# A change to a kernel

A Trainium2 kernel in raw Bass. Each change is traced through the code before it is run; then its result is given, and at the end why.

## The inputs

From the reference program:

~~~python
kernel_name = 'mk_gps_d1_gnn_r8_a1f707'
~~~

The reference program's inputs, by name, type and shape:

~~~text
x: float32 [1250, 512]
src: int32 [40000]
dst: int32 [40000]
edge_attr_20: float32 [40000, 20]
edge_attr_3: float32 [40000, 3]
edge_weight: float32 [40000]
L0_gnn_W_in2f_s: float32 [128, 128]
L0_gnn_W_in2f_v: float32 [128, 128]
L0_gnn_Wf1: float32 [20, 128]
L0_gnn_bf1: float32 [128]
L0_gnn_Wf2: float32 [128, 768]
L0_gnn_bf2: float32 [768]
L0_gnn_W1_s: float32 [256, 128]
L0_gnn_W1_v: float32 [256, 128]
L0_gnn_W2_s: float32 [128, 128]
L0_gnn_W2_v: float32 [128, 128]
L0_mix_Wq: float32 [512, 512]
L0_mix_bq: float32 [512]
L0_mix_Wk: float32 [512, 512]
L0_mix_bk: float32 [512]
L0_mix_Wv: float32 [512, 512]
L0_mix_bv: float32 [512]
L0_mix_Wo: float32 [512, 512]
L0_mix_bo: float32 [512]
L0_mix_gamma: float32 [512]
L0_mix_beta: float32 [512]
L0_ffn_router_w: float32 [8, 512]
L0_ffn_w_gate: float32 [8, 512, 1024]
L0_ffn_w_up: float32 [8, 512, 1024]
L0_ffn_w_down: float32 [8, 1024, 512]
~~~

## The kernel

This version passes the check below. Parts that the changes do not touch are left out, as marked.

~~~python
from contextlib import ExitStack
import concourse.bass as bass
from concourse import mybir
import numpy as np
F32 = mybir.dt.float32
BF16 = mybir.dt.bfloat16
I32 = mybir.dt.int32
U32 = mybir.dt.uint32
ALU = mybir.AluOpType
ACT = mybir.ActivationFunctionType
AX = mybir.AxisListType
P = 128
N, D = 1250, 512
NC_, CR = 10, 125
DJ = D // P
E = 40000
EP, EC = 125, 320
assert EP * EC == E
EF = E // P
# ... lines 20 to 28 left out
NG = -(-N // P)
# ... lines 30 to 55 left out
EX, HID = 8, 1024
# ... lines 57 to 69 left out
C_ID, C_TRI, C_IOTA = 0, P, 2 * P
# ... lines 71 to 74 left out
NKEEP = C_RANK + P
# ... lines 76 to 85 left out
def constants():
    c = np.zeros((P, NCONST), np.float32)
    c[:, C_ID:C_ID + P] = np.eye(P)
    c[:, C_TRI:C_TRI + P] = np.triu(np.ones((P, P)), 1)
# ... lines 90 to 117 left out
        self.eng, self.sem, self.n = eng, sem, 0
# ... lines 119 to 125 left out
def gps_layer(nc, t, out):
    ctx = ExitStack()
    with ctx:
        def sb(name, shape, dt=F32):
            return ctx.enter_context(nc.sbuf_tensor(name, shape, dt))
        def sem(name):
            return ctx.enter_context(nc.semaphore(name))
        table = nc.dram_tensor("node_table", (N, D), F32, kind="Internal").ap()
        edge_list = nc.dram_tensor("edge_list", (NT * P, RECW), F32, kind="Internal").ap()
        z_rows = nc.dram_tensor("z_rows", (N + P, D), F32, kind="Internal").ap()
        slot_list = nc.dram_tensor("slot_list", ((NBLK + 1) * BLK, 2), F32, kind="Internal").ap()
        acc = nc.dram_tensor("out_sums", (N + P, D), F32, kind="Internal").ap()
        psum = ctx.enter_context(nc.psum_tensor("psum", [P, 8 * 512], F32))
        bank = [psum[:, i * 512:(i + 1) * 512] for i in range(8)]
        const = sb("const", [P, NKEEP])
        ident = const[:, C_ID:C_ID + P]
        xrow = sb("xrow", [P, NC_, D])
# ... lines 143 to 156 left out
        bias = sb("bias", [P, D])
        wf2 = sb("wf2", [P, D])
        w_in = sb("w_in", [P, 2, P])
        w1 = sb("w1", [P, 4, P])
        w2 = sb("w2", [P, 2, P])
        routw = sb("routw", [P, DJ, EX])
        rout_v = sb("rout_v", [P, 3, EX])
        rout_s2, rout_v2 = sb("rout_s2", [P, EX]), sb("rout_v2", [P, 2, 3, EX])
        x_log = sb("x_log", [P, NC_, EX])
        passed, front_over, edges_over, w_scaled = sem("passed"), sem("front_over"), sem("edges_over"), sem("node_weights")
# ... lines 167 to 182 left out
        blocks = ctx.enter_context(ExitStack())
        block = blocks.enter_context(nc.Block())
        with ExitStack() as inner:
            def sbi(name, shape, dt=F32):
                return inner.enter_context(nc.sbuf_tensor(name, shape, dt))
# ... lines 188 to 226 left out
            ks = sbi("ks", [P, 2, D])
            x_space = sbi("x_space", [P, DJ * N + NC_ * D])
            xT = x_space[:, 0:DJ * N].rearrange("p (m n) -> p m n", m=DJ)
            xn = x_space[:, DJ * N:].rearrange("p (c d) -> p c d", c=NC_)
            wq, wk, wv, wo = (sbi(n, [P, DJ, D]) for n in ("wq", "wk", "wv", "wo"))
            rows = sbi("rows", [P, 5, D])
# ... lines 233 to 237 left out
            ke = spare[:, DJ * N:DJ * N + 2 * D].rearrange("p (a d) -> p a d", a=2)
            kt_ = sbi("kt_", [P, 2, D])
# ... lines 240 to 301 left out
            if True:
                @block.sync
                def _(sp):
                    flat = lambda n: t[n].rearrange("p t -> (p t)")
                    main = lambda n: flat(n)[0:P * EF].rearrange("(p t) -> p t", t=EF)
                    last = lambda n: flat(n)[P * EF:E].rearrange("(p t) -> p t", t=1)
# ... lines 308 to 310 left out
                    sp.dma_start(to_i[:ELAST, EF:EK], last("src")).then_inc(load_s, 16)
                    sp.dma_start(sconst[:], t["consts"][:, NKEEP:]).then_inc(load_c, 16)
                    sp.dma_start(const[:], t["consts"][:, 0:NKEEP]).then_inc(load_c, 16)
# ... lines 314 to 326 left out
                    sp.dma_start(from_i[:ELAST, EF:EK], last("dst")).then_inc(load_e, 16)
                    for c in range(NC_):
                        sp.dma_start(xrow[:CR, c, :], t["x"][c * CR:(c + 1) * CR, :]).then_inc(load_x, 16)
# ... lines 330 to 332 left out
                    for u in range(NQ):
# ... lines 334 to 338 left out
                        if u == KEYS_IN:
# ... lines 340 to 342 left out
                            for i, n in enumerate(("bk", "bv", "bo", "gamma", "beta")):
                                sp.dma_start(rows[:, i, :], t[n].to_broadcast([P, D])).then_inc(load_m, 16)
                        if u == ZEROS_OUT:
                            sp.wait_ge(quad_mm, u)
                            sp.dma_start(z_rows[N:N + P, :], zeros[:, 0:D]).then_inc(zeros_out, 16)
                            sp.dma_start(acc[N:N + P, :], zeros[:, 0:D]).then_inc(zeros_out, 16)
                            sp.wait_ge(dump_made, 1)
                            sp.dma_start(slot_list.rearrange("(p b) o -> p (b o)", p=P), dump[:].rearrange("p b o -> p (b o)")).then_inc(zeros_out, 16)
                        if u == QUERIES_IN:
# ... lines 352 to 355 left out
                            sp.dma_start(bias[:], t["bf2"].to_broadcast([P, D])).then_inc(load_w, 16)
                            sp.dma_start(wf2[:], t["wf2"]).then_inc(load_w, 16)
                            sp.dma_start(w1[:, 0:2, :], t["w1s"]).then_inc(load_w, 16)
                            sp.dma_start(w1[:, 2:4, :], t["w1v"]).then_inc(load_w, 16)
                            sp.dma_start(w2[:, 0, :], t["L0_gnn_W2_s"]).then_inc(load_w, 16)
                            sp.dma_start(w2[:, 1, :], t["L0_gnn_W2_v"]).then_inc(load_w, 16)
# ... lines 362 to 408 left out
                def _(pe):
# ... lines 410 to 432 left out
                    def turn_x(c):
# ... lines 434 to 438 left out
                        for j in range(DJ):
                            src = xn[:CR, c, 0:P] if j == 0 else xn[:CR, c, P + j - 1:D:3]
                            ins = nc.tensor.transpose(bank[c % 2][:, j * CR:(j + 1) * CR], src, const[:CR, C_ID:C_ID + CR])
# ... lines 442 to 471 left out
                    def kv_sums(c):
                        pe.wait_ge(v_rows, c + 1)
                        pe.wait_ge(ks_rows, c + 1)
                        for g in range(DJ):
                            ins = nc.tensor.matmul(bank[4 + g // 2][:, (g % 2) * 256:(g % 2) * 256 + P + 1], ks[:CR, c % 2, g * P:(g + 1) * P],
                                                   vs[:CR, c % 2, g, 0:P + 1], start=(c == 0 and g % 2 == 0), stop=(c == NC_ - 1),
                                                   skip_group_check=True)
# ... lines 479 to 502 left out
                    def turn_o(c):
# ... lines 504 to 508 left out
                        for j in range(DJ):
                            ins = nc.tensor.transpose(bank[2][:, j * CR:(j + 1) * CR], ao[:CR, c % 2, j * P:(j + 1) * P],
                                                      const[:CR, C_ID:C_ID + CR])
# ... lines 512 to 520 left out
                    def fold(n_):
                        pe.wait_ge(w_scaled, n_ + 1)
                        if n_ == 0:
                            for k, w in enumerate((w1[:, 2, :], w1[:, 3, :], w2[:, 0, :])):
                                nc.tensor.transpose(bank[4][:, k * P:(k + 1) * P], w, ident)
                            for j in range(DJ):
                                ins = nc.tensor.matmul(bank[5][:, 0:EX], const[:, C_ONE:C_ONE + P], routw[:, j, :], start=(j == 0), stop=(j == DJ - 1))
                        elif n_ == 1:
                            for a in range(2):
                                nc.tensor.matmul(bank[4][:, a * P:(a + 1) * P], w1T[:, a * P:(a + 1) * P], w2[:, 1, :], start=True, stop=True)
                            nc.tensor.matmul(bank[5][:, 0:2 * P], w2[:, 1, :], w1T, start=True, stop=True)
# ... lines 532 to 537 left out
                    def turn_final(c):
                        pe.wait_ge(x_final, c + 1)
                        pe.wait_ge(o_turned, min(c + 2, NC_))
                        for j in range(DJ):
                            ins = nc.tensor.transpose(bank[2][:, j * CR:(j + 1) * CR], xrow[:CR, c, j * P:(j + 1) * P], const[:CR, C_ID:C_ID + CR])
                        ins.then_inc(x_turned, 1)
                    def final_logits(c):
                        pe.wait_ge(x_cols, c + 1)
                        pe.wait_ge(o_norm, min(c + 3, NC_))
                        for j in range(DJ):
                            ins = nc.tensor.matmul(bank[0][:CR, 132 + c * EX:132 + (c + 1) * EX], xc[:, c % 2, j, :], routw[:, j, :],
                                                   start=(j == 0), stop=(j == DJ - 1), skip_group_check=True)
# ... lines 550 to 559 left out
                    nc.tensor.matmul(bank[MM][:, 328:328 + 3 * NB], const[:P // 2, C_ONE:C_ONE + P], diag[:].rearrange("p a b -> p (a b)"),
# ... lines 561 to 566 left out
                    for u in range(NQ):
# ... lines 568 to 573 left out
                        if u == SORT_AT + 1:
                            pe.wait_ge(ranked, 1)
                            nc.tensor.matmul(bank[MM][:, 0:3 * NB], const[:P // 2, C_ONE:C_ONE + P], sorted_[:].rearrange("p a b -> p (a b)"),
# ... lines 577 to 622 left out
                def _(act):
# ... lines 624 to 698 left out
                    nc.scalar.copy(tri_b[:], const[:, C_TRI:C_TRI + P])
# ... lines 700 to 737 left out
                def _(dve):
                    link = dve_chain.on(dve)
                    def weights_a(g):
# ... lines 741 to 747 left out
                        nc.vector.tensor_reduce(rn[:, g % 2, 0:n_], rsq[:, 0:n_], AX.X, ALU.add).then_inc(sq_done, 1)
# ... lines 749 to 758 left out
                    def equal(u):
                        iota = const[:, C_IOTA:C_IOTA + W].unsqueeze(1)
# ... lines 761 to 790 left out
                    def ranks():
                        h_ = P // 2
                        iota = const[:h_, C_IOTA:C_IOTA + NB]
                        own = const[:h_, C_TILE:C_TILE + 1]
# ... lines 795 to 797 left out
                        link(nc.vector.tensor_reduce(rank[:], beats[:], AX.X, ALU.add))
# ... lines 799 to 802 left out
                    def tables_a():
# ... lines 804 to 807 left out
                        link(nc.vector.tensor_reduce(ns[:], ng, AX.X, ALU.max))
# ... lines 809 to 816 left out
                        for j in range(SCOLS):
                            s = const[:, C_TILE + j:C_TILE + j + 1].to_broadcast([P, NG])
# ... lines 819 to 822 left out
                        link(nc.vector.tensor_reduce(tb[:, TS, :], past[:], AX.X, ALU.add))
                    def tables_b():
                        for j in range(SCOLS):
                            pick = inside[:, j, :].unsqueeze(1).to_broadcast([P, TS, NG])
                            link(nc.vector.tensor_tensor(spread[:], tile0[:].rearrange("p g j -> p j g"), pick, ALU.mult))
                            link(nc.vector.tensor_reduce(t_lo[:, j, :], spread[:], AX.X, ALU.add))
                            link(nc.vector.tensor_tensor(spread[:], tile1[:].rearrange("p g j -> p j g"), pick, ALU.mult))
                            link(nc.vector.tensor_reduce(t_hi[:, j, :], spread[:], AX.X, ALU.add))
                        s = const[:, C_TILE:C_TILE + SCOLS].unsqueeze(2).to_broadcast([P, SCOLS, TS])
# ... lines 832 to 837 left out
                    def constants_in(c):
                        dve.wait_ge(table_mm, NC_)
                        nc.vector.tensor_tensor(xn[:CR, c, :], xn[:CR, c, :], rows[:CR, 2, :], ALU.add).then_inc(added_in, 1)
                        nc.vector.tensor_tensor(xrow[:CR, c, :], xrow[:CR, c, :], rows[:CR, 4, :], ALU.add).then_inc(added_in, 1)
# ... lines 842 to 896 left out
                    def mixed(c):
# ... lines 898 to 901 left out
                        nc.vector.tensor_tensor(xrow[:CR, c, :], xrow[:CR, c, :], yy, ALU.add).then_inc(x_final, 1)
                    def keep_folded(n_):
                        dve.wait_ge(once_mm, TABLES + 1 + n_)
                        if n_ == 0:
                            nc.vector.tensor_copy(kt_[:, 0, 0:3 * P], bank[4][:, 0:3 * P])
                            for w, m in ((routw, DJ), (rout_v, 3)):
                                ins = nc.vector.scalar_tensor_tensor(w[:], bank[5][:, 0:EX].unsqueeze(1).to_broadcast([P, m, EX]), -1.0 / D, w[:], ALU.mult, ALU.add)
                        elif n_ == 1:
                            nc.vector.tensor_copy(w1[:, 2:4, :], bank[4][:, 0:2 * P].rearrange("p (a d) -> p a d", a=2))
                            nc.vector.tensor_copy(w12T, bank[5][:, 0:2 * P])
                            ins = nc.vector.tensor_copy(rout_s2[:], bank[5][:, 2 * P:2 * P + EX])
                        else:
                            ins = nc.vector.tensor_copy(rout_v2[:], bank[4][:, 0:6 * EX].rearrange("p (a i e) -> p a i e", a=2, i=3))
                        ins.then_inc(w_scaled, 1)
# ... lines 916 to 944 left out
                    for k, v in enumerate((nt, off, end)):
                        ins = nc.vector.tensor_scalar(diag[:, k, :], const[:P // 2, C_ID:C_ID + NB], v[:P // 2, 0:1], None, ALU.mult)
# ... lines 947 to 953 left out
                    link(nc.vector.tensor_reduce(tail[:], picked[:], AX.X, ALU.add))
# ... lines 955 to 962 left out
                    for u in range(1, NQ + 1):
# ... lines 964 to 981 left out
                        if u in STAT_AT:
                            if u == min(STAT_AT):
                                dve.wait_ge(load_x, 16 * NC_)
                            for c in STAT_AT[u]:
                                ins = nc.vector.bn_stats(stats[:CR, c, :], xrow[:CR, c, :])
# ... lines 987 to 994 left out
                        if u in NORM_AT:
                            dve.wait_ge(root_done, 1)
                            dve.wait_ge(zeroed, 16 * ZI)
                            for c in NORM_AT[u]:
                                nc.vector.tensor_scalar(xn[:CR, c, :], xrow[:CR, c, :], mv[:CR, c, 0:1], rstd[:CR, c:c + 1],
# ... lines 1000 to 1020 left out
                        if u == KV_END:
# ... lines 1022 to 1024 left out
                            nc.vector.tensor_scalar(w1[:, 0, :], w1[:, 0, :], Y0 * a, None, ALU.mult)
                            nc.vector.tensor_scalar(w1[:, 1, :], w1[:, 1, :], a / float(np.sqrt(3.0)), None, ALU.mult)
                            nc.vector.tensor_scalar(w1[:, 2, :], w1[:, 2, :], a, None, ALU.mult)
                            nc.vector.tensor_scalar(w1[:, 3, :], w1[:, 3, :], Y0 * a, None, ALU.mult)
                            nc.vector.tensor_scalar(w2[:], w2[:], b, None, ALU.mult).then_inc(w_scaled, 1)
# ... lines 1030 to 1040 left out
                            at_v.update(offsets(dve, OFFS_AT[u]))
                        if u - 1 in FOLD_AT:
                            keep_folded(FOLD_AT[u - 1])
                    dve.wait_ge(x_turned, 2 * NC_)
                    nc.vector.tensor_copy(x_log[:CR].rearrange("p c e -> p (c e)"), bank[0][:CR, 132:132 + NC_ * EX]).then_inc(front_over, 1)
        w_ctx = ctx.enter_context(ExitStack())
        halves = [w_ctx.enter_context(nc.sbuf_tensor(n_, [P, max(3 * DJ * HID, NG * 8 * P)], F32)) for n_ in ("shared0", "shared")]
        shared0, shared = halves
# ... lines 1049 to 1054 stand in the diff
        with ExitStack() as agg_ctx:
            agg = shared[:, 0:NG * 8 * P].rearrange("p (g c) -> p g c", g=NG)
            with ExitStack() as edge_ctx:
                def sbe(name, shape, dt=F32):
                    return edge_ctx.enter_context(nc.sbuf_tensor(name, shape, dt))
                NU = NS // TS
                G = 8
                LEAD = 3
                er = shared0[:, 0:NS * RECW].rearrange("p (u j r) -> p u j r", u=NU, j=TS)
                hT = sbe("hT", [P, 2, TS * P])
                gat = shared0[:, NS * RECW:NS * RECW + G * D].rearrange("p (g d) -> p g d", g=G)
# ... lines 1066 to 1074 left out
                if True:
                    @block.sync
                    def _(sp):
# ... lines 1078 to 1080 left out
                            return read_row(sp, scratch[0:1, :].bitcast(I32)[:, bass.ds(st * TS, TS)], 0, NT - 1)
                        def load(u, st, read):
                            tiles = numbers(st)
                            if read is not None:
                                wait_alone(sp, summed, read)
                            fetch(u, tiles)
                        def fetch(u, tiles):
                            for j in range(TS):
# ... lines 1089 to 1094 stand in the diff
                        for u in range(NU - 1):
                            fetch(u, ahead[u])
# ... lines 1097 to 1102 stand in the diff
                        def gather(k):
                            ix = er[:, k // TS, k % TS, RDST:RDST + 1].bitcast(U32)
                            nc.gpsimd.indirect_dma_start(out=gat[:, k % G, :], out_offset=None, in_=table,
                                                         in_offset=bass.IndirectOffsetOnAxis(ap=ix, axis=0)).then_inc(gathered[k % G], 16)
                        for k in range(G - 1):
                            if k % TS == 0:
                                pool.wait_ge(rec_in[k // TS], 16 * TS)
                            gather(k)
# ... lines 1111 to 1117 left out
                        with pool.Fori(0, n) as it:
# ... lines 1119 to 1121 left out
                    def _(act):
# ... lines 1123 to 1143 left out
                        def super_tiles(it, nu, last):
                            groups = read_row(act, st_group[:].rearrange("p i u -> p (i u)")[:, bass.ds(it * 8, nu)], 0, NG - 1)
                            for u in range(nu):
                                for j in range(TS):
                                    k = u * TS + j + LEAD
                                    if not last or k + TS < NE:
                                        seed(k, it * NS + (k + TS))
                                    if j == 1 and (not last or u + 2 < ENDS):
                                        copy_hidden(u, it * NU + (u + 2))
                                store_sums(it * NU + u, groups[u])
                        with act.Fori(0, n) as it:
# ... lines 1155 to 1157 left out
                    def _(dve):
                        n = n_passes(dve)
                        def messages(k, q, st, landed):
# ... lines 1161 to 1166 left out
                            nc.vector.tensor_tensor(m[:, 1:7, :].rearrange("p (a i) f -> p a i f", a=2),
                                                    g[:, P:D].rearrange("p (i f) -> p i f", i=3).unsqueeze(1).to_broadcast([P, 2, 3, P]),
# ... lines 1169 to 1178 left out
                        with dve.Fori(0, n) as it:
# ... lines 1180 to 1182 left out
                    def _(pe):
# ... lines 1184 to 1189 left out
                        def filters(k):
                            nc.tensor.matmul(WP[k % TS][:], hT[:, (k // TS) % 2, (k % TS) * P:(k % TS + 1) * P], wf2[:],
                                             start=False, stop=True, skip_group_check=True).then_inc(w_mm, 1)
                        def sums(u, st):
                            pe.wait_ge(made, st * (2 * TS) + 2 * TS)
                            pe.wait_ge(sums_read, st + 1)
                            for j in range(TS):
                                nc.tensor.matmul(SUMS[j * W:(j + 1) * W, 0:4 * P], er[:, u, j, RO:RO + W],
                                                 msg[:, (u % 2) * TS + j, 0:4, :].rearrange("p c f -> p (c f)"),
                                                 start=False, stop=True, skip_group_check=True)
                            for v in range(1, 4):
                                for j in range(TS):
                                    ins = nc.tensor.matmul(SUMS[j * W:(j + 1) * W, 4 * P:8 * P].rearrange("w (c f) -> w c f", f=P)[:, 0:v + 1:v, :],
                                                           er[:, u, j, RO + v * W:RO + (v + 1) * W],
                                                           msg[:, (u % 2) * TS + j, 3 + v:8:4 - v, :],
                                                           start=False, stop=(v == 3), skip_group_check=True)
# ... lines 1206 to 1222 left out
                        def super_tiles(it, nu, last):
                            for u in range(nu):
# ... lines 1225 to 1227 left out
                                if not last or u + 1 < nu:
# ... lines 1229 to 1232 left out
                                if not last or u + 2 < nu:
                                    turn_hidden((u + 2) % NU, st + 2, it * (16 * TS) + 16 * TS * (1 + (u + 2) // NU))
                                sums(u, st)
                        with pe.Fori(0, n) as it:
                            super_tiles(it, NU, False)
                        super_tiles(n, ENDS, True)
            aggT = agg_ctx.enter_context(nc.sbuf_tensor("aggT", [P, 8, NG * P], F32))
            agg_turned, placed_a, placed_b, placed_c, parted = (sem(n_) for n_ in (
                "sums_turned", "sums_placed_a", "sums_placed_b", "sums_placed_c", "groups_parted"))
            if True:
                def place_sums(copy, at, i, g, half_, done):
                    src = bank[i % 4 * 2 + half_][:].rearrange("p (c j w) -> p c w j", c=4, j=TS)
                    for j in range(TS):
                        ins = copy(aggT[:].rearrange("p c (w b) -> p c w b", b=NB)[:, half_ * 4:half_ * 4 + 4, :, bass.ds(at[g, j], 1)], src[:, :, :, j:j + 1])
# ... lines 1247 to 1293 left out
            with ExitStack() as node_ctx:
                def sbn(name, shape, dt=F32):
                    return node_ctx.enter_context(nc.sbuf_tensor(name, shape, dt))
                sT = sbn("sT", [P, N])
                z = sbn("z", [P, ZB - 2, D])
                z_at = [z[:, i, :] for i in range(ZB - 2)] + [bias[:], wf2[:]]
                s_r, s_l = scratch[:, 0:500], scratch[:, 500:1000]
                RT = [P, NC_, EX]
                lg2, t1, t2, mtot, pos, pos_2 = (scratch[:, 1000 + i * NC_ * EX:1000 + (i + 1) * NC_ * EX].rearrange("p (c e) -> p c e", c=NC_)
# ... lines 1303 to 1308 stand in the diff
                cnt_f, off_e = sbn("cnt_f", [P, EX]), sbn("off_e", [P, EX])
                start_f = sbn("start_f", [P, 2 * EX + 1])
                share = sbn("share", [P, EX + 1])
                runs = sbn("runs", [P, EX, 2])
                low, high = sbn("low", [P, EX]), sbn("high", [P, EX])
                tok = sbn("tok", [P, NC_], I32)
# ... lines 1315 to 1321 stand in the diff
                tok_in, acc_in = sem("tokens_loaded"), sem("residual_out")
                nvar, nroot = sem("node_var"), sem("node_root")
                REACH = [(n0 + nn) // CR for n0, nn in COLS]
                AT = 2
                if True:
                    @block.sync
                    def _(sp):
                        sp.dma_start(tok[:CR, :], t["token_cols"]).then_inc(tok_in, 16)
# ... lines 1330 to 1332 left out
                        for c in range(NC_):
                            sp.wait_ge(z_done, c + 1)
                            sp.dma_start(z_rows[c * CR:(c + 1) * CR, :], z_at[c % ZB][:CR, :]).then_inc(z_out[c % ZB], 16)
                        for u in range(ZB):
                            sp.wait_ge(z_out[u], 16 * len(range(u, NC_, ZB)))
                    @block.tensor
                    def _(pe):
                        def layer(k):
                            n0, nn = COLS[k]
                            nc.tensor.matmul(bank[k][:, 0:nn], w1[:, 0, :], aggT[:, 0, n0:n0 + nn], start=True, stop=False)
                            nc.tensor.matmul(bank[k][:, 0:nn], w1[:, 1, :], aggT[:, 4, n0:n0 + nn], start=False, stop=True).then_inc(n_mm, 1)
# ... lines 1344 to 1363 stand in the diff
                            rows_of(c)
# ... lines 1365 to 1371 stand in the diff
                        act.wait_ge(edges_over, 1)
                        def layer(k):
                            n0, nn = COLS[k]
                            act.wait_ge(n_mm, k + 1)
                            if k:
                                act.wait_ge(s_done, k)
                            l = s_l[:, 0:nn]
                            nc.scalar.activation(s_r[:, 0:nn], bank[k][:, 0:nn], ACT.Relu)
# ... lines 1380 to 1393 left out
                        def normalise(c):
# ... lines 1395 to 1397 left out
                            nc.scalar.activation(z_at[c % ZB][:CR, :], xrow[:CR, c, :], ACT.Identity, scale=rstd[:CR, c:c + 1],
                                                 bias=mneg[:CR, c:c + 1]).then_inc(z_done, 1)
# ... lines 1400 to 1409 left out
                    def _(dve):
                        link = dve_chain.on(dve)
                        nc.vector.memset(zero80[:], 0.0)
                        nc.vector.memset(before[:, 0:1], 0.0)
                        nc.vector.memset(start_f[:, 0:1], 0.0)
                        nc.vector.memset(share[:, 0:1], 0.0)
                        dve.wait_ge(tok_in, 16)
                        nc.vector.tensor_scalar(tok_2[:CR, :, 0], tok[:CR, :], 0xFFE0, None, ALU.bitwise_and)
                        link(nc.vector.tensor_scalar(tok_2[:CR, :, 1], tok[:CR, :], 0x1F, None, ALU.bitwise_and))
                        nc.vector.tensor_copy(tok_b[:CR], tok_2[:CR])
                        for k in range(2):
                            nc.vector.tensor_copy(pair[:CR, k, :, 0].bitcast(I32), tok[:CR, :])
                        def soft(k):
                            n0, nn = COLS[k]
# ... lines 1424 to 1445 stand in the diff
                            link(nc.vector.tensor_reduce(m[:CR, :], lg_, AX.X, ALU.max))
                            link(nc.vector.tensor_tensor(t1[:CR], lg_, m[:CR, :].unsqueeze(2).to_broadcast(R_), ALU.is_equal))
                            link(nc.vector.tensor_tensor(t2[:CR], t1[:CR], rev, ALU.mult))
# ... lines 1449 to 1459 stand in the diff
                        dve.wait_ge(p_mm2, 1)
                        link(nc.vector.tensor_tensor_scan(before[:, 1:], bank[5][:, 0:NC_ * EX], zero80[:], 0.0, ALU.add, ALU.max))
                        link(nc.vector.tensor_tensor(cnt_f[:], before[:, NC_:NC_ * EX + 1:NC_], before[:, 0:NC_ * EX:NC_], ALU.subtract))
                        link(nc.vector.tensor_scalar(cnt_i[:], cnt_f[:], 1.0, float(HALF - 1), ALU.max, ALU.add))
                        link(nc.vector.tensor_scalar(cnt_i[:], cnt_i[:], HALF.bit_length() - 1, None, ALU.arith_shift_right))
                        link(nc.vector.tensor_copy(cnt_f[:], cnt_i[:]))
                        link(nc.vector.tensor_tensor_scan(low[:], cnt_f[:], zero80[:, 0:EX], 0.0, ALU.add, ALU.max))
                        link(nc.vector.tensor_copy(cnt_i[:], low[:]))
# ... lines 1468 to 1472 left out
                        link(nc.vector.tensor_tensor(cnt_f[:], cnt_f[:], share[:, 1:], ALU.subtract))
                        link(nc.vector.tensor_scalar(runs[:, :, 0], cnt_f[:], 0.5, 1.0, ALU.mult, ALU.max))
                        link(nc.vector.tensor_tensor_scan(start_f[:, 1:], runs[:].rearrange("p e k -> p (e k)"), zero80[:, 0:2 * EX], 0.0, ALU.add, ALU.max))
                        nc.vector.tensor_copy(starts[:], start_f[0:1, :]).then_inc(routed, 1)
                        nc.vector.tensor_scalar(low[:], share[:, 0:EX], 1.0, None, ALU.subtract)
                        link(nc.vector.scalar_tensor_tensor(high[:], runs[:, :, 0], 2.0, share[:, 0:EX], ALU.mult, ALU.add))
                        nc.vector.tensor_scalar(high[:], high[:], 1.0, None, ALU.add)
# ... lines 1480 to 1486 stand in the diff
                        nc.vector.scalar_tensor_tensor(t1[:CR], pos[:CR], 1.0 / HALF, each(low[:CR, :]), ALU.mult, ALU.is_lt)
                        link(nc.vector.scalar_tensor_tensor(t2[:CR], pos[:CR], 1.0 / HALF, each(high[:CR, :]), ALU.mult, ALU.is_ge))
                        link(nc.vector.tensor_tensor(t2[:CR], t2[:CR], t1[:CR], ALU.subtract))
                        link(nc.vector.scalar_tensor_tensor(pos[:CR], t2[:CR], float(HALF), pos_2[:CR], ALU.mult, ALU.add))
                        link(nc.vector.tensor_tensor(prod[:CR], oh[:CR], pos[:CR].unsqueeze(1).to_broadcast([CR, 2, NC_, EX]), ALU.mult))
                        link(nc.vector.tensor_reduce(slot_f[:CR], prod[:CR], AX.X, ALU.add))
                        nc.vector.tensor_copy(slots[:CR], slot_f[:CR])
# ... lines 1494 to 1497 left out
        with ExitStack() as inner:
            def sbi(name, shape, dt=F32):
                return inner.enter_context(nc.sbuf_tensor(name, shape, dt))
# ... lines 1501 to 1506 left out
            zb = sbi("zb", [P, D])
            zT = sbi("zT", [P, DJ, BLK])
            zN = sbi("zN", [P, DJ, BLK])
            sg = sbi("sg", [P, 2, D])
            hid = sbi("hid", [P, 2, D])
            hidT = sbi("hidT", [P, HM, BLK])
            yo = sbi("yo", [P, D])
            yraw = sbi("yraw", [P, D])
            sums_in, last_to = sbi("sums_in", [P, D]), sbi("last_to", [P, 2])
# ... lines 1516 to 1523 left out
            if True:
# ... lines 1525 to 1530 left out
                def _(sp):
                    sp.wait_ge(z_in, 32)
                    sp.wait_ge(x2_done, NC_)
                    for c in range(NC_):
                        sp.dma_start(acc[c * CR:(c + 1) * CR, :], xrow[:CR, c, :]).then_inc(acc_in, 16)
                    sp.wait_ge(acc_in, 16 * NC_)
                    sp.wait_ge(routed, STARTS)
                    with sp.Fori(0, EX // 2 - 1) as e2:
# ... lines 1539 to 1548 left out
                def _(pool):
                    nb = n_blocks(pool)
# ... lines 1551 to 1565 left out
                    enter(0, 2)
                    for u in range(ZB):
                        pool.wait_ge(z_out[u], 16 * len(range(u, NC_, ZB)))
                    pool.wait_ge(ids_found, 1)
                    gather(first_ids[:, 0:1])
                    enter(2, 6)
                    pool.wait_ge(ids_found, 2)
                    pool.wait_ge(turned, 2)
# ... lines 1574 to 1580 stand in the diff
                        wait_alone(pool, y_out, b * 16 + (LISTED - 32))
                        pool.dma_start(to[:], slot_list[bass.ds(b * BLK - 2 * BLK, BLK), :]).then_inc(to_in, 16)
# ... lines 1583 to 1588 stand in the diff
                    wait_alone(pool, y_out, nb * 16 + (LISTED - 16))
                    nc.gpsimd.indirect_dma_start(out=sums_in[:], out_offset=None, in_=acc,
                                                 in_offset=bass.IndirectOffsetOnAxis(ap=last_to[:, 0:1].bitcast(U32), axis=0)).then_inc(last_in, 16)
                    wait_alone(pool, gated, nb + 1)
                    pool.wait_ge(stored, 16)
                    nc.gpsimd.indirect_dma_start(out=out, out_offset=bass.IndirectOffsetOnAxis(ap=last_to[:, 0:1].bitcast(U32), axis=0),
                                                 in_=yo[:], in_offset=None, bounds_check=N - 1, oob_is_err=False).then_inc(last_out, 16)
                    pool.wait_ge(last_out, 16)
                @block.tensor
                def _(pe):
# ... lines 1599 to 1609 left out
                    def run_blocks(first, end, parts):
                        with pe.Fori(first, end) as b:
                            def hidden(dest, w, h_):
                                for j in range(DJ):
                                    for lo, hi, u in parts:
                                        ins = nc.tensor.matmul(dest[lo:hi, :], zT[:, j, lo:hi], w[u][:, j, h_ * D:(h_ + 1) * D],
                                                               start=(j == 0), stop=(j == DJ - 1), skip_group_check=True)
# ... lines 1617 to 1622 left out
                            def down(m):
                                for lo, hi, u in parts:
                                    ins = nc.tensor.matmul(Y[lo:hi, :], hidT[:, m, lo:hi], wdown[u][:, m, :],
                                                           start=(m == 0), stop=(m == HM - 1), skip_group_check=True)
# ... lines 1627 to 1651 left out
                    with pe.Fori(0, EX // 2 - 1) as e2:
# ... lines 1653 to 1663 left out
                def _(act):
                    nb = n_blocks(act)
                    act.wait_ge(z_done, NC_)
# ... lines 1667 to 1676 left out
                    with act.Fori(1, nb) as b:
# ... lines 1678 to 1682 left out
                def _(dve):
                    nb = n_blocks(dve)
# ... lines 1685 to 1694 left out
                    def picks(n_):
                        for h_ in range(2):
                            c0, c1 = h_ * NC_ // 2, (h_ + 1) * NC_ // 2
                            R_ = [CR, c1 - c0, P]
                            nc.vector.tensor_tensor(pick[:CR, n_, c0:c1, :], const[:CR, C_RANK:C_RANK + P].unsqueeze(1).to_broadcast(R_),
# ... lines 1700 to 1711 left out
                        nc.vector.tensor_copy(first_ids[:, n_:n_ + 1], bank[5 + n_][:, 0:1]).then_inc(ids_found, 1)
                    read_ids(0)
                    picks(1)
                    read_ids(1)
                    dve.wait_ge(turned, 2)
                    nc.vector.tensor_copy(zT[:], Y[:].rearrange("p (j n) -> p j n", j=DJ)).then_inc(zt_done, 1)
                    def gate(b):
                        dve.wait_ge(y_bank, b + 2)
# ... lines 1720 to 1727 stand in the diff
                            dve.wait_ge(silu_done, b * 2 + (h_ + 1))
                            dve.wait_ge(gu_mm, b * 4 + (2 * h_ + 2))
                            ins = nc.vector.tensor_tensor(hid[:, h_, :], sg[:, h_, :], UP[h_][:], ALU.mult)
                            if h_ == 0:
                                ins.then_inc(hid_first, 1)
                                dve.wait_ge(hid_first, b + 1)
                                for i in range(BLK // W):
                                    for q in range(P // W):
                                        ins = nc.vector.transpose(hidT[q * W:(q + 1) * W, 0:DJ, i * W:(i + 1) * W],
                                                                  hid[i * W:(i + 1) * W, 0, :].rearrange("t (j p) -> t j p", j=DJ)[:, :, q * W:(q + 1) * W])
# ... lines 1738 to 1747 stand in the diff
                    nc.vector.scalar_tensor_tensor(yo[:], bank[4][:], last_to[:, 1:2], sums_in[:], ALU.mult, ALU.add).then_inc(gated, 1)
        blocks.close()
def _by_component(w):
    return np.ascontiguousarray(np.stack([w[:P]] + [w[P + i::3] for i in range(3)], axis=1))
def kernel(**inputs):
    import concourse.bacc as bacc
    from concourse.bass_utils import run_bass_kernel_spmd
# ... lines 1755 to 1758 left out
    four = lambda w: np.ascontiguousarray(np.stack([w[:, 0, :, 0], w[:, 1, :, 0], w[:, 1, :, 1], w[:, 0, :, 1]], axis=1).reshape(w.shape[0], D))
    host = {
# ... lines 1761 to 1768 left out
        "wo": np.ascontiguousarray(a["L0_mix_Wo"].reshape(DJ, P, D).transpose(1, 0, 2)),
        "bq": np.ascontiguousarray(a["L0_mix_bq"].reshape(DJ, P).T),
    }
    for n in ("bk", "bv", "bo", "gamma", "beta"):
        host[n] = a["L0_mix_" + n].reshape(1, D)
# ... lines 1774 to 1782 left out
    out = nc.dram_tensor("out_x", (N, D), F32, kind="ExternalOutput").ap()
# ... lines 1784 to 1786 left out
~~~

## The check

Each version is built for the chip and then run in the instruction-level simulator with its race detector on. The run must end, and the outputs must be finite and agree with the reference within bounds. A version can fail by a data race, a semaphore race, a deadlock, NaN or inf, wrong values, a read of memory that it has not written, or a refusal by the build. The simulator fills memory that was never written with NaN and refuses most reads of bytes that still belong to an earlier tile. The race detector takes semaphore waits and drains, with what follows from them, as order. Queue order serves between TensorE's matmuls and transposes, except in the row-tile case below; on another engine it does not order a compute instruction's write after an earlier compute instruction's read, whatever the distance. It also counts as data races, when nothing orders them, two engines on one PSUM bank and 32-partition quadrant, reads included; two matmuls from different row tiles of one tiling mode into one bank and quadrant; and two Pool instructions in which different Q7 cores both read or both write the same 16 partitions, the cores being counted from each operand's start partition. A wait on an engine's compute instruction covers its earlier compute instructions. Most reads of SBUF or PSUM bytes last written under another tensor's name are refused, padding included.

## Change 1, to the kernel above

~~~diff
--- before.py
+++ after.py
@@ -1049,6 +1049,8 @@
         wgate, wup, wdown = ([h_[:, i_ * DJ * HID:(i_ + 1) * DJ * HID].rearrange("p (j h) -> p j h", j=nj) for h_ in halves]
                              for i_, nj in enumerate((DJ, DJ, HM)))
         w_in_s = [sem(f"expert_loaded{u}") for u in range(2)]
+        joined = w_ctx.enter_context(nc.sbuf_tensor("joined", [P, 2, 3, P + EX], F32))
+        joined_s = sem("weights_joined")
         w_views = [(wgate, t["L0_ffn_w_gate"].rearrange("e (j p) h -> p (e j) h", p=P), DJ),
                    (wup, t["L0_ffn_w_up"].rearrange("e (j p) h -> p (e j) h", p=P), DJ),
                    (wdown, t["L0_ffn_w_down"].rearrange("e (m p) d -> p (e m) d", p=P), HM)]
@@ -1089,6 +1091,7 @@
                                 sp.dma_start(er[:, u, j, :], edge_list[bass.ds(tiles[j] * P, P), :]).then_inc(rec_in[u], 16)
                         ahead = [numbers(u) for u in range(NU - 1)]
                         sp.wait_ge(front_over, 1)
+                        sp.wait_ge(w_scaled, 4)
                         sp.wait_ge(zeroed, 16 * ZI)
                         for i in range(3):
                             sp.wait_ge(placed[i], 16 * sum(min(QC, EK - u * QC) for u in range(i, NQ, 3)))
@@ -1097,6 +1100,9 @@
                         with sp.Fori(0, n) as it:
                             for u in range(NU):
                                 load((u + NU - 1) % NU, it * NU + (u + NU - 1), it * NU + (u + 2))
+                        for i in range(3):
+                            sp.dma_start(joined[:, :, i, 0:P], w1[:, 2:4, :]).then_inc(joined_s, 16)
+                            sp.dma_start(joined[:, :, i, P:], rout_v2[:, :, i, :]).then_inc(joined_s, 16)
                     @block.gpsimd
                     def _(pool):
                         n = n_passes(pool)
@@ -1303,6 +1309,7 @@
                                           for i in range(6))
                 oh, prod = sbn("oh", [P, 2, NC_, EX]), sbn("prod", [P, 2, NC_, EX])
                 m1, m2, mx, dd, mneg = (sbn(n_, [P, NC_]) for n_ in ("m1", "m2", "mx", "dd", "mneg"))
+                v_log = sbn("v_log", [P, NC_, EX])
                 zero80 = sbn("zero80", [P, NC_ * EX])
                 before = sbn("before", [P, NC_ * EX + 1])
                 cnt_i = sbn("cnt_i", [P, EX], I32)
@@ -1315,7 +1322,7 @@
                 tok_2 = sbn("tok_2", [P, NC_, 2], I32)
                 n_mm, n_copied, s_soft, s_done = (sem(n_) for n_ in (
                     "node_mm", "node_soft_steps", "node_soft", "node_s_done"))
-                g_mm, x2_done, z_done, l_mm = (sem(n_) for n_ in ("gnn_mm", "x2_done", "z_done", "logits_mm"))
+                g_mm, x2_done, z_done = (sem(n_) for n_ in ("gnn_mm", "x2_done", "z_done"))
                 z_out, d_done, e_done, m_done, p_mm2 = (sem(n_) for n_ in (
                     "z_out", "gap_done", "gap_exp", "choices", "prefix_mm"))
                 z_out = [z_out] + [sem(f"z_out{i}") for i in range(1, ZB)]
@@ -1344,20 +1351,22 @@
                         def rows_of(c):
                             k = next(i for i, r in enumerate(REACH) if c < r)
                             cols = slice(c * CR, (c + 1) * CR)
-                            out_, log_ = bank[3 + c % 3][:CR, :], bank[6][:CR, c * EX:(c + 1) * EX]
+                            v_, s_ = bank[3 + c % 3][:CR, :], bank[6 + c % 2][:CR, 0:P]
                             if c >= 3:
                                 pe.wait_ge(x2_done, c - 2)
-                            for i in range(3):
+                            for i in (1, 2, 0):
                                 for a, ch in enumerate((5 + i, 1 + i)):
-                                    nc.tensor.matmul(out_[:, P + i:D:3], aggT[:, ch, cols], w1[:, 2 + a, :], start=(a == 0), stop=(a == 1), skip_group_check=True)
-                                    nc.tensor.matmul(log_, aggT[:, ch, cols], rout_v2[:, a, i, :], start=(i == 0 and a == 0), stop=False, skip_group_check=True)
+                                    nc.tensor.matmul(v_[:, i * (P + EX):(i + 1) * (P + EX)], aggT[:, ch, cols], joined[:, a, i, :],
+                                                     start=(a == 0), stop=(a == 1 and i > 0), skip_group_check=True)
                             pe.wait_ge(s_done, k + 1)
-                            nc.tensor.matmul(out_[:, 0:P], sT[:, cols], w2[:, 0, :], start=True, stop=True, skip_group_check=True).then_inc(g_mm, 1)
-                            nc.tensor.matmul(log_, sT[:, cols], rout_s2[:], start=False, stop=True, skip_group_check=True).then_inc(l_mm, 1)
+                            if c >= 2:
+                                pe.wait_ge(x2_done, c - 1)
+                            nc.tensor.matmul(v_[:, P:P + EX], sT[:, cols], rout_s2[:], start=False, stop=True, skip_group_check=True)
+                            nc.tensor.matmul(s_, sT[:, cols], w2[:, 0, :], start=True, stop=True, skip_group_check=True).then_inc(g_mm, 1)
                         pe.wait_ge(placed_a, NG)
                         pe.wait_ge(placed_b, NG - len(BY_ACT))
                         pe.wait_ge(placed_c, len(BY_ACT))
-                        pe.wait_ge(w_scaled, 4)
+                        pe.wait_ge(joined_s, 16 * 6)
                         for k in range(len(COLS)):
                             layer(k)
                         for c in range(NC_):
@@ -1365,7 +1374,7 @@
                         pe.wait_ge(m_done, 1)
                         by_e = mtot[:CR].rearrange("p c e -> p e c")
                         nc.tensor.matmul(bank[5][:, 0:NC_ * EX], const[:CR, C_ONE:C_ONE + P], by_e, start=True, stop=True).then_inc(p_mm2, 1)
-                        nc.tensor.matmul(bank[7][:CR, 0:NC_ * EX], const[:CR, C_TRI:C_TRI + CR], by_e, start=True, stop=True).then_inc(p_mm2, 1)
+                        nc.tensor.matmul(bank[0][:CR, 0:NC_ * EX], const[:CR, C_TRI:C_TRI + CR], by_e, start=True, stop=True).then_inc(p_mm2, 1)
                     @block.scalar
                     def _(act):
                         nc.scalar.preload_act_table_set("natural_log_exp_and_others")
@@ -1424,22 +1433,31 @@
                             dve.wait_ge(s_soft, k + 1)
                             nc.vector.scalar_tensor_tensor(sT[:, n0:n0 + nn], s_r[:, 0:nn], LOG2, s_l[:, 0:nn],
                                                            ALU.subtract, ALU.add).then_inc(s_done, 1)
+                        def parts(c):
+                            return bank[3 + c % 3][:CR, 0:3 * (P + EX)].rearrange("p (i d) -> p i d", i=3)
+                        def logits(c):
+                            dve.wait_ge(g_mm, c + 1)
+                            nc.vector.tensor_reduce(v_log[:CR, c, :], parts(c)[:, :, P:].rearrange("p i e -> p e i"), AX.X, ALU.add)
                         def residual(c):
-                            dve.wait_ge(g_mm, c + 1)
-                            nc.vector.tensor_tensor(xrow[:CR, c, :], xrow[:CR, c, :], bank[3 + c % 3][:CR, :], ALU.add).then_inc(x2_done, 1)
+                            nc.vector.tensor_tensor(xrow[:CR, c, 0:P], xrow[:CR, c, 0:P], bank[6 + c % 2][:CR, 0:P], ALU.add)
+                            of_v = xrow[:CR, c, P:].rearrange("p (d i) -> p d i", i=3)
+                            nc.vector.tensor_tensor(of_v, of_v, parts(c)[:, :, 0:P].rearrange("p i d -> p d i"), ALU.add).then_inc(x2_done, 1)
                             dve.wait_ge(x2_done, c + 1)
                             link(nc.vector.bn_stats(stats[:CR, c, :], xrow[:CR, c, :]))
                             link(nc.vector.bn_aggr(mv[:CR, c, :], stats[:CR, c, :]))
                             nc.vector.tensor_scalar(mneg[:CR, c:c + 1], mv[:CR, c, 0:1], -1.0, None, ALU.mult)
                             nc.vector.tensor_scalar(rstd[:CR, c:c + 1], mv[:CR, c, 1:2], EPS, None, ALU.add).then_inc(nvar, 1)
                         soft(0)
+                        logits(0)
                         residual(0)
                         soft(1)
-                        for c in range(1, NC_):
+                        for c in range(1, NC_ - 1):
+                            logits(c)
                             residual(c)
                             if c == AT + 1:
                                 soft(2)
-                        dve.wait_ge(l_mm, NC_)
+                        dve.wait_ge(g_mm, NC_)
+                        link(nc.vector.tensor_reduce(v_log[:CR, NC_ - 1, :], parts(NC_ - 1)[:, :, P:].rearrange("p i e -> p e i"), AX.X, ALU.add))
                         R_ = [CR, NC_, EX]
                         rev = const[:CR, C_REV:C_REV + EX].unsqueeze(1).to_broadcast(R_)
                         def first_max(lg_, m, k):
@@ -1449,11 +1467,12 @@
                             link(nc.vector.tensor_reduce(mx[:CR, :], t2[:CR], AX.X, ALU.max))
                             link(nc.vector.tensor_tensor(oh[:CR, k], t2[:CR], mx[:CR, :].unsqueeze(2).to_broadcast(R_), ALU.is_equal))
                         lg = prod[:CR, 0]
-                        link(nc.vector.tensor_tensor(lg, bank[6][:CR, 0:NC_ * EX].rearrange("p (c e) -> p c e", c=NC_), x_log[:CR], ALU.add))
+                        link(nc.vector.tensor_tensor(lg, v_log[:CR], x_log[:CR], ALU.add))
                         first_max(lg, m1, 0)
                         link(nc.vector.scalar_tensor_tensor(lg2[:CR], oh[:CR, 0], -BIG, lg, ALU.mult, ALU.add))
                         first_max(lg2[:CR], m2, 1)
                         nc.vector.tensor_tensor(mtot[:CR], oh[:CR, 0], oh[:CR, 1], ALU.add).then_inc(m_done, 1)
+                        residual(NC_ - 1)
                         link(nc.vector.tensor_tensor(dd[:CR], m2[:CR], m1[:CR], ALU.subtract))
                         dve.wait_ge(nroot, 3 * NC_)
                         nc.vector.tensor_tensor(dd[:CR], dd[:CR], rstd[:CR, :], ALU.mult).then_inc(d_done, 1)
@@ -1480,7 +1499,7 @@
                         nc.vector.scalar_tensor_tensor(off_e[:], share[:, 0:EX], -0.5, start_f[:, 0:2 * EX:2], ALU.mult, ALU.add)
                         dve.wait_ge(p_mm2, 2)
                         by_c = lambda a: a.rearrange("p (e c) -> p c e", c=NC_)
-                        link(nc.vector.tensor_tensor(pos[:CR], by_c(bank[7][:CR, 0:NC_ * EX]), by_c(before[:CR, 0:NC_ * EX]), ALU.add))
+                        link(nc.vector.tensor_tensor(pos[:CR], by_c(bank[0][:CR, 0:NC_ * EX]), by_c(before[:CR, 0:NC_ * EX]), ALU.add))
                         each = lambda a: a.unsqueeze(1).to_broadcast(R_)
                         link(nc.vector.tensor_tensor(pos[:CR], pos[:CR], each(before[:CR, 0:NC_ * EX:NC_]), ALU.subtract))
                         nc.vector.scalar_tensor_tensor(pos_2[:CR], each(off_e[:CR, :]), float(BLK), pos[:CR], ALU.mult, ALU.add)
@@ -1574,7 +1593,6 @@
                     gather(first_ids[:, 1:2])
                     enter(6, 2 * NC_)
                     pool.wait_ge(y_out, LISTED)
-                    pool.wait_ge(acc_in, 16 * NC_)
                     with pool.Fori(2, nb + 1) as b:
                         wait_alone(pool, turned, b + 1)
                         pool.dma_start(ids[:], slot_list[bass.ds(b * BLK, BLK), :]).then_inc(ids_in, 16)
@@ -1583,6 +1601,7 @@
                         wait_alone(pool, ids_in, b * 16 - 16)
                         gather(ids[:, 0:1])
                         wait_alone(pool, to_in, b * 16 - 16)
+                        pool.wait_ge(acc_in, 16 * NC_)
                         give(b)
                     pool.dma_start(last_to[:], slot_list[bass.ds(nb * BLK - BLK, BLK), :]).then_inc(to_in, 16)
                     wait_alone(pool, to_in, nb * 16)
@@ -1720,8 +1739,8 @@
                         dve.wait_ge(y_out, b * 16 + LISTED)
                         dve.wait_ge(to_in, b * 16 + 16)
                         nc.vector.tensor_scalar(yo[:], yraw[:], to[:, 1:2], None, ALU.mult).then_inc(gated, 1)
-                    def block_(b, last):
-                        if last is not None:
+                    def block_(b, last, first_given=False):
+                        if last is not None and not first_given:
                             gate(last)
                         dve.wait_ge(zt_done, b + 1)
                         for h_ in range(2):
@@ -1738,10 +1757,13 @@
                                 ins.then_inc(first_turned, 1)
                             else:
                                 ins.then_inc(hid_done, 1)
+                        if first_given:
+                            gate(last)
                         turn(b * 16 + 32)
                         copy_turned(b + 3)
                     block_(0, None)
-                    with dve.Fori(1, nb) as b:
+                    block_(1, 0, first_given=True)
+                    with dve.Fori(2, nb) as b:
                         block_(b, b - 1)
                     dve.wait_ge(last_in, 16)
                     dve.wait_ge(y_mm, nb)
~~~

### Trace

1. Hunks, in the diff's order:
 - `joined` [P,2,3,136] F32 (3264 B a partition) is added in `w_ctx`, and the semaphore `joined_s` beside it.
 - SP gains `wait_ge(w_scaled, 4)` before the edge loads.
 - SP gains six SBUF-to-SBUF DMAs into `joined` after its edge loop.
 - `v_log` [P,10,8] (320 B) is added. `l_mm` is dropped.
 - `rows_of` now uses `v_` in banks 3 to 5, 408 columns, and `s_` in bank 6 or 7. The order is i = 1, 2, 0. PE waits on `joined_s` 96 in place of `w_scaled` 4.
 - The second prefix matmul and its read move from bank 7 to bank 0.
 - DVE gains `logits` and a split `residual`, and `residual(9)` moves behind `m_done`.
 - Pool's `acc_in` wait moves into the loop, before `give(b)`.
 - DVE peels block 1 and runs `gate(0)` after `hid_done`.

2. Does `w_scaled` reach 4 without the new SP work? KV_END gives one. `keep_folded(0)`, `(1)` and `(2)` give one each. All are DVE increments in the front loop, before `front_over`, which SP already awaits. Value 4 therefore covers the copy into `w1[:, 2:4, :]` and the one into `rout_v2`, and it adds no cycle.

3. DMA shapes: `joined[:, :, i, 0:P]` is [P,2,128] and `w1[:, 2:4, :]` is [P,2,128]. `joined[:, :, i, P:]` is [P,2,8] and `rout_v2[:, :, i, :]` is [P,2,8]. Dim 0 carries the partitions and both ends are SBUF and F32. For i = 0, 1, 2 the destinations are disjoint and cover all 136 columns. Six DMAs of 16 give 96, which is exactly `16 * 6`. The Trainium skill's DMA page says only the full count means that all data landed. PE waits for the full total, so every byte is written under `joined` before the first matmul reads it.

4. Can the `joined` bytes still be in use by front tensors? SP has awaited `front_over`, `zeroed` and the `placed` sums, and has gone through its loop on `summed`, before the six DMAs. `w_ctx` outlives the later phases, so nothing later lies over the bytes. The full space total cannot be formed, since many allocations are left out.

5. Accumulation in `v_`, with c = 0 in bank 3:
 - i=1: a=0 with start writes columns 136:272 and a=1 adds.
 - i=2: start clears the whole bank's bits, but i=1 is already complete and its data stays. Columns 272:408 are then built.
 - i=0: start clears again, columns 0:136 are written, and a=1 adds with stop False.
 - `rout_s2` into 128:136 with start=False finds the bits set by i=0 and adds.
 Would the order 0, 1, 2 have lost this? Yes, since a later start would clear those bits. The order used avoids that. The `s_` start is in bank 6 or 7 and does not touch bank 3. The extent of 408 F32 is within 512.

6. Sum of parts: logits are the sum over i of columns P: of each part, the scalar term entering only at i=0. `parts(c)[:, :, P:]` rearranged to [CR,8,3] and reduced over X gives [CR,8]. For the vector part, column P+3d+i of `xrow` matches `of_v[d,i]`, added to part i, element d. Channels `5+i` with `w1[:,2]` and `1+i` with `w1[:,3]` are as before. The values agree with the old form.

7. Bank reuse. PE at c=3 waits `x2_done` 1, so `logits(0)` and `residual(0)` have read bank 3. At c=2, before `s_`, it waits `x2_done` 1, so bank 6 is free. At c=9 it waits 7 for bank 3 and 8 for bank 7. DVE reaches `residual(8)` inside `range(1, 9)`, needing only `g_mm` 9, so the stronger wait makes no cycle. For c=0 and 1, banks 6 and 7 were last read by `place_sums`, and PE has awaited `placed_a`, `placed_b` and `placed_c`. `g_mm` sits on the later `s_` matmul. The TensorE page states that matmuls complete in program order, so `g_mm` covers `v_` as well.

8. `soft(2)` still runs at c=3. The new wait at row c requires only `residual(c-2)`, which precedes DVE's need for row c, so its placement adds nothing to the `s_done` relation.

9. DVE hazards. `v_log` rows 0 to 8 are covered by each `wait_ge(x2_done, c + 1)`, since that instruction comes after `logits(c)`. Row 9 is linked. The first residual add and the second write disjoint `xrow` columns and both precede that wait, so `bn_stats` reads completed data. Each add has one PSUM and one SBUF tensor input, and the reduce has one PSUM input, so the operands are legal.

10. After `m_done`, PE writes bank 5 and bank 0 while DVE runs `residual(9)` on bank 3 and bank 7. Bank 5 last held c=8, read before `m_done`. Bank 0 held `layer(0)`. ACT's read of it precedes `s_soft`, which DVE awaited in `soft(0)`, so `m_done` orders it. Leaving the prefix in bank 7 would have collided, and the move avoids that. DVE reads bank 0 after `p_mm2` 2. Expert work depends on ids from `picks`, behind that read on DVE, and zT follows through `zt_done`. `residual(9)` gives `nvar` before DVE's `wait_ge(nroot, 3 * NC_)`, so ACT can finish.

11. Pool: before `give(b)`, trip b=2 touches `slot_list`, `ids`, `to` and `z_rows`, and not `acc`. The wait stands before `give(2)`. The last gather of `acc` follows the loop. Could the loop be empty? `runs` has a floor of 1 per expert, so nb is at least 8 and the loop runs. The same bound makes the peeled block 1 exist.

12. Gate peel. After `block_(0)`, `copy_turned(3)` has passed, so `turned` is 3. Pool b=2 needs `turned` 3 and `y_out` LISTED, then issues `to` (giving `to_in` 16) and the z gather. `gate(0)` needs `to_in` 16 and `y_bank` 2. Does Pool need `gated` earlier? The z gather precedes `give(2)`, so `turn(48)` behind `gate(0)` gets its data. No cycle shows. `block_(2)` then gates 1, a middle trip gates b-1, and the last gates nb-2. The tail adds the final one, so the total of `gated` is unchanged.

13. Does anything rely on `gate(0)` preceding `hid_done` of block 1? ACT's fill of `yraw` for block 1 must follow `gate(0)`'s read. If it waits on `gated`, it is safe. If it took the order only through `hid_done` and the down matmuls, the order is lost. The ACT lines 1667 to 1682 are left out, so this stays open. No printed line shows a fault, and with an explicit wait there is no cycle, since `gate(0)` comes directly behind `hid_done`.

14. Weighing: accumulation order, bank reuse, the DMA count and the moved waits all close. The riskiest new access is the start=False matmul on columns 128:136, closed by the order `(1, 2, 0)`. Next is bank 7 read by the delayed `residual(9)`, closed by the move to bank 0. What remains is the unseen `yraw` order (a race) and the unsummed space. The forecast is a pass.

Verdict before the run: it passes the check (chance of passing: 73 in 100).

### Result

The version passed the check.

## Why change 1 passed

A near version failed with a data race:

~~~text
PsumBankConflict: PSUM bank conflict (core 0): PE WRITE(psum) and the earlier DVE READ(psum) both use PSUM bank 6, partitions 0-31, and nothing orders them: the earlier instruction is DVE instruction #1617 and engine PE is only synchronized with DVE instructions through #1615.
Prior Instruction I-9452 : DVE TensorTensor out=[dt.float32@xrow_set:[[5120, 125], [1, 128]]] in=[dt.float32@xrow_set:[[5120, 125], [1, 128]], dt.float32@psum_set+3072:[[4096, 125], [1, 128]]] op=AluOpType.add 
[cut]
~~~

From that version to this one (the hunks that bear on the fault; 6 others are left out):

~~~diff
--- before.py
+++ after.py
@@ -1355,9 +1355,11 @@
                             if c >= 3:
                                 pe.wait_ge(x2_done, c - 2)
-                            for i in range(3):
+                            for i in (1, 2, 0):
                                 for a, ch in enumerate((5 + i, 1 + i)):
                                     nc.tensor.matmul(v_[:, i * (P + EX):(i + 1) * (P + EX)], aggT[:, ch, cols], joined[:, a, i, :],
                                                      start=(a == 0), stop=(a == 1 and i > 0), skip_group_check=True)
                             pe.wait_ge(s_done, k + 1)
+                            if c >= 2:
+                                pe.wait_ge(x2_done, c - 1)
                             nc.tensor.matmul(v_[:, P:P + EX], sT[:, cols], rout_s2[:], start=False, stop=True, skip_group_check=True)
                             nc.tensor.matmul(s_, sT[:, cols], w2[:, 0, :], start=True, stop=True, skip_group_check=True).then_inc(g_mm, 1)
~~~

The easiest place to break is the scalar product `s_` in `bank[6 + c % 2]`. It alternates between two banks, while `v_` rotates through three. The wait for `v_`, `pe.wait_ge(x2_done, c - 2)` from `c >= 3`, is one row too weak for `s_`: row c rewrites the bank that `residual(c - 2)` reads, and that read is covered only at `x2_done` c - 1. At c = 2 the old wait is absent altogether.

This version adds `if c >= 2: pe.wait_ge(x2_done, c - 1)` before the `s_` matmul. The increment sits on the later vector add, so the wait also covers the scalar add before it.

The near version lacks that wait. Its message names a DVE add over 128 columns of `xrow` at offset 0 and of PSUM at 3072 = 6 * 512, which is `residual(0)` on bank 6. The PE write is not printed; likely it is row 2's `s_` matmul. PE was synchronized only through DVE #1615, and the read is #1617. The deciding rule, two engines on one bank and 32-partition quadrant with nothing ordering them, comes from the check and the message; the PSUM page describes the same collision on hardware.

The same hunk orders the parts `(1, 2, 0)`. By the PSUM page a later `start=True` clears the bank's bits, so with 0 first the `rout_s2` product would overwrite the logits of part 0.

The trace in hindsight. The forecast was right. Step 7 decided it: at c = 2 PE waits for `x2_done` 1, and at c = 9 for 7 and then 8, which recounts correctly for banks 3 and 7. Step 5 closes the accumulation order. Step 10 (ACT's read of bank 0), step 11 (`n_blocks`) and step 12 (`copy_turned`) rest partly on left-out lines. Step 13 left the order of ACT's fill of `yraw` against the moved `gate(0)` open, and step 14 left the space total unsummed; the pass settles the space, and the order for the simulator only.

To carry over. When a PSUM output is split over rings of different depth, derive a reuse wait for each ring from its own reader: with two banks, row c needs the reads of row c - 2 finished, which a wait sized for three banks does not give.
